# A change to a kernel

A Trainium2 kernel in raw Bass. Each change is traced through the code before it is run; then its result is given, and at the end why.

## The inputs

The reference program's inputs, by name, type and shape:

~~~text
L0_attn_x: float32 [4, 256, 512]
L0_attn_Wq: float32 [512, 512]
L0_attn_Wk: float32 [128, 512]
L0_attn_Wv: float32 [128, 512]
L0_attn_Wo: float32 [512, 512]
L0_ffn_W1: float32 [512, 2048]
L0_ffn_fc1_bias: float32 [2048]
L0_ffn_W2: float32 [2048, 512]
L0_ffn_fc2_bias: float32 [512]
L1_attn_w_qkv: float32 [768, 512]
L1_attn_b_qkv: float32 [768]
L1_attn_w_dense: float32 [512, 512]
L1_attn_b_dense: float32 [512]
L1_ffn_w12: float32 [1024, 512]
L1_ffn_b12: float32 [1024]
L1_ffn_w3: float32 [512, 512]
L1_ffn_b3: float32 [512]
~~~

## The kernel

This version passes the check below. Parts that the changes do not touch are left out, as marked.

~~~python
from contextlib import ExitStack
import numpy as np
import concourse.bass as bass
from concourse import mybir
F32 = mybir.dt.float32
F32R = mybir.dt.float32r
BF16 = mybir.dt.bfloat16
ALU = mybir.AluOpType
ACT = mybir.ActivationFunctionType
AX = mybir.AxisListType
P = 128
B, T, D = 4, 256, 512
HD = 16
NH, NKV = 32, 8
REP = NH // NKV
KT = D // P
QKV = (NH + 2 * NKV) * HD
S = 4
UH = NH // S
TT = T // P
NT = B * TT
HALF = B * T // 2
HT = HALF // P
ROWS = 96
MROW = 4 * HD
EPS = 1e-5
SCALES = (1.0 / 4.0, 1.0 / 16.0)
MASKED = -1e38
CHUNKS = (2048 // P, 512 // P)
ACC = (0, 1, 2, 6)
HID = (5, 4, 3, 7)
def attention_start(L):
    n0, u0 = B * L, B * S * L
    o = [("ln", n0), ("xn", n0, 0), ("xn", n0, 1), ("store_xn", n0)]
    for pair in (2, 0):
        o += [("qkv", n0, pair), ("store", n0, pair)]
    o += [("load_km", n0, 0), ("load_q", n0, 0), ("load_q", n0, 1),
          ("qkv", n0, 1), ("store", n0, 1), ("load_ke", n0, 0),
          ("stats", L, 1), ("ln", n0 + 1), ("stats", L, 2), ("v", n0), ("xn", n0 + 1, 0), ("xn", n0 + 1, 1), ("store_xn", n0 + 1),
          ("stats", L, 3), ("load_km", n0, 1), ("load_ke", n0, 1)]
    for pair, u in ((0, u0), (1, u0 + 1)):
        o += [("qkv", n0 + 1, pair), ("store", n0 + 1, pair)]
        o += [("m", u, i) for i in range(8)]
    k = o.index(("m", u0 + 1, 3))
    o = o[:k] + [("mt", u0), ("mrow", u0)] + o[k:] + [("load_q", n0, 2), ("load_q", n0, 3)]
    return [x for x in o if x[0] != "stats" or L == 0]
def attention_order(L):
    n0, u0, u1 = B * L, B * S * L, B * S * (L + 1)
    o = []
    for u in range(u0, u1):
        n, s = divmod(u, S)
        b = n - n0
        more = b < B - 1
        for i in range(8):
            if i == 0:
                if s == 0 and b > 0:
                    o += [("load_ke", n, 1), ("load_q", n, 3)]
                if s > 1 and more:
                    o += [("load_q", n + 1, s - 1)]
                if s == 2 and more:
                    o += [("load_km", n + 1, 1), ("load_ke", n + 1, 0)]
                if s > 0 and not more:
                    o += [("load_xf", L, s - 1)]
            o += [("st", u, i)]
            if u + 2 < u1:
                o += [("m", u + 2, i)]
            if i == 1 and u > u0:
                o += [("pv", u - 1, 1)]
            if i == 2 and s == 0 and b > 0:
                o += [("v", n)]
            if i == 2 and u + 1 < u1:
                o += [("mt", u + 1), ("mrow", u + 1)]
            if i == 3 and s == 1 and more:
                o += [("load_km", n + 1, 0), ("load_q", n + 1, 0)]
            if i in (2, 3, 4, 5) and u > u0:
                o += [("norm", u - 1, i - 2)]
            if i == 5:
                o += [("pv", u, 0)]
            if more and (s, i) == (0, 3):
                o += [("qkv", n + 1, 2), ("store", n + 1, 2)]
            if b > 0 and more and (s, i) == (0, 6):
                o += [("qkv", n + 1, 0), ("store", n + 1, 0)]
            if b > 0 and more and (s, i) == (2, 2):
                o += [("qkv", n + 1, 1), ("store", n + 1, 1)]
            if b > 0 and (s, i) in ((1, 1), (1, 4)):
                o += [("wo", n - 1, i // 4)]
            if b + 2 < B:
                if (s, i) == (2, 6):
                    o += [("ln", n + 2)]
                if (s, i) in ((3, 1), (3, 4)):
                    o += [("xn", n + 2, i // 4)]
                if (s, i) == (3, 4):
                    o += [("store_xn", n + 2)]
            if not more:
                for at, x in {(2, 3): ("up", 0), (2, 5): ("up", 1), (2, 7): ("down", 0)}.items():
                    if at == (s, i):
                        o += [("split", L) + x]
                if (s, i) == (3, 4):
                    o += [("up", L, 0)]
    o += [("load_xf", L, 3), ("pv", u1 - 1, 1)]
    o += [("norm", u1 - 1, k) for k in range(4)]
    last = [("hidden", L, 0), ("wo", n0 + B - 1, 0), ("wo", n0 + B - 1, 1)]
    return o + ([("up", L, 1)] + last if L == 0 else last + [("up", L, 1)])
def ffn_order(L):
    C = CHUNKS[L]
    o = []
    start = attention_start(1) if L == 0 else []
    for c in range(2 * C + 1):
        if c < 2 * C:
            if c > 1:
                o += [("up", L, c)]
            if c > 0:
                o += [("hidden", L, c)]
            if c + 2 < 2 * C:
                o += [("split", L, "up", c + 2)]
        late = [x for x in start if x[0] == "load_q" and x[2] > 1]
        if L == 0 and c >= 2 * C - 8:
            fills = [x for x in start if x not in late]
            k = c - (2 * C - 8)
            share = -(-len(fills) // 8)
            o += fills[share * k:share * k + share // 2]
        if c + 1 < 2 * C:
            o += [("split", L, "down", c + 1)]
        if c >= 1:
            if (c - 1) % C == 0:
                o += [("bias", L, (c - 1) // C)]
            o += [("down", L, c - 1)]
            if (c - 1) % C == C - 1:
                h = (c - 1) // C
                o += [("add", L, h)]
                o += [("stats", 1, h)] if L == 0 else [("out", h)]
        if L == 0 and c >= 2 * C - 8:
            o += fills[share * k + share // 2:share * k + share]
        if L == 0 and c == 2 * C - 1:
            o += late
        if L == 0 and 2 * C - 14 <= c < 2 * C - 10:
            o += [("split", 1, "attn", c - (2 * C - 14))]
    return o
def program_order():
    o = [("stats", 0, 0)]
    start = attention_start(0)
    k = start.index(("qkv", 0, 2))
    o += start[:k] + [("split", 0, "attn", 0), ("split", 0, "attn", 1)] + start[k:]
    k = o.index(("qkv", 1, 0))
    o = o[:k] + [("split", 0, "attn", 2), ("split", 0, "attn", 3)] + o[k:]
    for L in range(2):
        o += attention_order(L) + ffn_order(L)
    return o
def work_banks(order, wk):
    bank, before, last = {}, {}, {}
    beside, turn = False, 0
    for x in order:
        if x[0] == "mt" and x[1] % (B * S) == B * S - 1:
            beside = True
        if x == ("st", B * S, 0):
            beside = False
        if x in wk:
            if beside:
                k = 3 if x[0] == "mt" and x[1] % (B * S) == B * S - 1 else (3, 7)[turn % 2]
            else:
                k = 3 + turn % 3
            turn += 1
            bank[x], before[x] = k, last.get(k)
            last[k] = x
    return bank, before
def numbered(order, *kinds):
    return {x: k for k, x in enumerate(x for x in order if x[0] in kinds)}
def build(nc, x_in, attn_w, up_w, down_w, up_b, qkv_b, out_b, rope, out):
    order = program_order()
    wk = numbered(order, "m", "mt", "xn", "qkv", "v", "wo")
    cp = numbered(order, "xn", "qkv")
    sp = numbered(order, "split")
# ... lines 173 to 175 left out
    ups = numbered(order, "up")
    downs = numbered(order, "down")
    adds = numbered(order, "add")
    bank_of, before = work_banks(order, wk)
    units_done, hidden_done, count = {}, {}, {"pv": 0, "hidden": 0}
    for x in order:
        if x[0] == "hidden" or x[0] == "pv" and x[2] == 1:
            count[x[0]] += 1
        if x in wk:
            units_done[x], hidden_done[x] = count["pv"], count["hidden"]
    hips = {x: k for k, x in enumerate(x for x in order if x[0] == "qkv" and x[1] >= B)}
    qscr = nc.dram_tensor("q_parts", (2 * B, S, 2 * HD, UH * T), F32, kind="Internal").ap()
    kscr = nc.dram_tensor("k_parts", (2 * B, 4, HD, NKV * T), F32, kind="Internal").ap()
    xscr = nc.dram_tensor("xn_parts", (2, 2, P, 2 * KT, HALF), F32, kind="Internal").ap()
    with ExitStack() as ctx:
        def sb(name, shape, dt=F32):
            return ctx.enter_context(nc.sbuf_tensor(name, shape, dt))
        def sem(name):
            return ctx.enter_context(nc.semaphore(name))
        banks = ctx.enter_context(nc.psum_tensor("banks", [P, 8, 512], F32))
        x_res = sb("x_res", [P, NT, D])
        w_qkv = sb("w_qkv", [P, 2, KT, QKV], F32R)
        w_out = sb("w_out", [P, 2, S, D], F32R)
        raw = sb("raw", [P, 2, 1536])
        w_up = sb("w_up", [P, 2, 2, 1024], F32R)
        w_down = sb("w_down", [P, 2, 2, 512], F32R)
        xn = sb("xn", [P, TT, D])
        xnT = sb("xnT", [P, 2, KT, T], F32R)
# ... lines 204 to 247 left out
        raw_loaded = [sem(f"raw_loaded{k}") for k in range(2)]
        hi_split = sem("hi_split")
        lo_split = sem("lo_split")
# ... lines 251 to 254 left out
        wk_filled = sem("wk_filled")
        wk_copied = sem("wk_copied")
        wk_emptied = sem("wk_emptied")
# ... lines 258 to 266 left out
        o_turned = sem("o_turned")
# ... lines 268 to 271 left out
        ctx_lo = sem("ctx_lo")
# ... lines 273 to 277 left out
        xf_loaded = [sem(f"xf_loaded{k}") for k in range(2)]
        up_done = sem("up_done")
# ... lines 280 to 282 left out
        lo_done = sem("lo_done")
        bias_added = sem("bias_added")
        down_done = sem("down_done")
        added = sem("added")
        out_done = sem("out_done")
        def st_index(u, i):
            return 8 * u + i
        def unit(u):
            n, s = divmod(u, S)
            return n, s, s // 2
        def stores_in(layers, slot):
            return sum(k % 2 == slot for x, k in stg.items() if x[1] < B * layers)
        def work_bank(x):
            return bank_of[x]
        def last_fill(x, b):
            return [y for y in order[:order.index(x)] if bank_of.get(y) == b][-1]
        def stat_tiles(x):
            _, L, h = x
            w = TT if L == 0 else HT
            return range(w * h, w * h + w)
# ... lines 303 to 315 left out
        def wait_weights_free(eng, L, what, k):
            if what == "attn" and L == 1:
                eng.wait_ge(wk_filled, wk[("wo", B - 1, 1)] + 1)
            if what == "up" and L == 1 and k < 2:
                eng.wait_ge(down_done, 2 * CHUNKS[0])
            if what == "up" and ups[("up", L, k)] >= 2:
                eng.wait_ge(up_done, ups[("up", L, k)] - 1)
            if what == "down" and downs[("down", L, k)] >= 2:
                eng.wait_ge(down_done, downs[("down", L, k)] - 1)
        IDENT, ZEROED, ONES_V, M_ROWS, ALL_MADE = 2, 3, 5, 6, 13
        block = ctx.enter_context(nc.Block())
        @block.sync
        def _(sp_):
            for b in range(B):
                sp_.dma_start(x_res[:, TT * b:TT * b + TT, :],
                              x_in[b].rearrange("(t p) d -> p t d", p=P)).then_inc(x_loaded[b], 16)
            for dst, src in ((table[:, :, :], rope), (bias_qkv[:, :], qkv_b), (bias_up[:, :], up_b)):
                sp_.dma_start(dst, src).then_inc(c_loaded, 16)
            sp_.wait_ge(made, ZEROED)
            for row in (0, 32):
                sp_.dma_start(bias_raw[row:row + 2, :, :], out_b).then_inc(c_loaded, 16)
            for x in order:
                if x[0] == "store_xn":
                    n = x[1]
                    L, b = divmod(n, B)
                    sp_.wait_ge(wk_emptied, wk[("xn", n, 1)] + 1)
                    if n >= 1:
                        sp_.wait_ge(xn_stored, 16 * n)
                    sp_.dma_start(xscr[L, b // 2, :, :, (b % 2) * T:(b % 2) * T + T],
                                  xnT[:, :, :, :].rearrange("p h k t -> p (h k) t").bitcast(F32)).then_inc(xn_stored, 16)
                if x[0] == "store":
                    _, n, pair = x
                    k = stg[x]
                    if n < B:
                        sp_.wait_ge(wk_emptied, wk[("qkv", n, pair)] + 1)
                    else:
                        sp_.wait_ge(rot_lo, hips[("qkv", n, pair)] + 1)
                    if pair < 2:
                        for j in range(2):
                            dst = qscr[n, 2 * pair + j].rearrange("(h d) (g t) -> (d g) h t", h=2, g=UH)
                            sp_.dma_start(dst, stage[:, k % 2, :, j, :].bitcast(F32)).then_inc(staged[k % 2], 16)
                    else:
                        for j in range(2):
                            dst = kscr[n].rearrange("(h e) d (g t) -> e (d g) h t", e=2, g=NKV)[j]
                            sp_.dma_start(dst, stage[:, k % 2, :, 0, :].bitcast(F32)).then_inc(staged[k % 2], 16)
                if x[0] == "load_q":
                    _, n, s = x
                    k = stg[("store", n, s // 2)]
                    sp_.wait_ge(staged[k % 2], 32 * (k // 2 + 1))
                    if n % B:
                        sp_.wait_ge(st_filled, st_index(S * (n - 1) + s, 7) + 1)
                    elif n:
                        sp_.wait_ge(up_done, ups[("up", 0, (s // 2 + 1) * CHUNKS[0] - 1)] + 1)
                    for e in range(2):
                        sp_.dma_start(big[32 * e:32 * e + 32, s, :, :].rearrange("p g t -> p (g t)").bitcast(F32),
                                      qscr[n, s]).then_inc(q_loaded[s], 16)
                if x[0] in ("load_km", "load_ke"):
                    kind, n, f = x
                    k = stg[("store", n, 2)]
                    sp_.wait_ge(staged[k % 2], 32 * (k // 2 + 1))
                    g = slice(4 * f * T, (4 * f + 4) * T)
                    buf, done = (k_max, km_loaded[f]) if kind == "load_km" else (k_exp, ke_loaded[f])
                    if n and kind == "load_km":
                        sp_.wait_ge(wk_filled, wk[("m", S * (n - 1) + 2 * f + 1, 7)] + 1)
                    elif n:
                        sp_.wait_ge(st_filled, st_index(S * (n - 1) + 2 * f + 1, 7) + 1)
                    sp_.dma_start(buf[0:4 * HD, 4 * f:4 * f + 4, :].rearrange("p g t -> p (g t)").bitcast(F32),
                                  kscr[n].rearrange("q d x -> (q d) x")[:, g]).then_inc(done, 16)
                if x[0] == "mrow":
                    u = x[1]
                    n, s, f = unit(u)
                    sp_.wait_ge(wk_emptied, wk[("mt", u)] + 1)
                    sp_.dma_start(big[MROW:MROW + 1, s, :, :].bitcast(F32),
                                  max_t[:, u % 2, :].bitcast(F32)).then_inc(m_loaded[s], 16)
                if x[0] == "load_xf":
                    _, L, e = x
                    h, part = divmod(e, 2)
                    sp_.wait_ge(xn_stored, 16 * B * (L + 1))
                    sp_.wait_ge(st_filled, st_index(S * (B * L + B - 1) + e, 7) + 1)
                    for rows in (slice(0, 64), slice(64, P)):
                        sp_.dma_start(big[rows, e, :, :].rearrange("p g t -> p (g t)").bitcast(F32),
                                      xscr[L, h, rows, part * KT:part * KT + KT].rearrange("p k t -> p (k t)")
                                      ).then_inc(xf_loaded[h], 16)
                if x[0] == "out":
                    h = x[1]
                    for t in range(HT):
                        tile = HT * h + t
                        sp_.wait_ge(added, 4 * adds[("add", 1, h)] + t + 1)
                        sp_.dma_start(out[tile // TT, (tile % TT) * P:(tile % TT) * P + P, :],
                                      x_res[:, tile, :]).then_inc(out_done, 16)
            sp_.wait_ge(out_done, 16 * NT)
        @block.gpsimd
        def _(pool):
            def load(k, x):
                src, n, _ = piece(*x[1:])
                pool.dma_start(raw[:, k % 2, 0:n], src).then_inc(raw_loaded[k % 2], 16)
            pieces = [x for x in order if x[0] == "split"]
            load(0, pieces[0])
# ... lines 414 to 444 left out
            def in_order():
                pool.wait_ge(*last[0])
            for x in order:
                if x[0] == "split" and sp[x] + 2 < len(pieces):
                    pool.wait_ge(lo_split, sp[x] + 1)
                    load(sp[x] + 2, pieces[sp[x] + 2])
                if x[0] == "norm" and x[2] == 3:
# ... lines 452 to 455 left out
                    nc.gpsimd.tensor_tensor(ctxT[:, 1, s, :], o_t[:, :], ctxT[:, 0, s, :].bitcast(F32),
                                            ALU.subtract).then_inc(ctx_lo, 1)
                    last[0] = (ctx_lo, u + 1)
                if x[0] == "qkv" and x[1] >= B:
# ... lines 460 to 475 left out
        def _(pe):
            def work(x):
                k, y = bank_of[x], before[x]
                if y:
                    pe.wait_ge(wk_emptied, wk[y] + 1)
                if k == 7 and (not y or units_done[x] > units_done[y]):
                    pe.wait_ge(o_turned, units_done[x])
                if k in (4, 5) and y and hidden_done[x] > hidden_done[y]:
                    pe.wait_ge(lo_done, hidden_done[x])
                return k
            def three(out_ap, lhs, rhs, first, last, **kw):
                for j, (a, b_) in enumerate(((0, 0), (1, 0), (0, 1))):
                    mm = nc.tensor.matmul(out_ap, lhs(a), rhs(b_), start=first and j == 0, stop=last and j == 2, **kw)
                return mm
            pe.wait_ge(made, IDENT)
            for x in order:
                if x[0] == "xn":
                    _, n, t = x
                    k = work(x)
                    pe.wait_ge(ln_done, TT * n + t + 1)
                    for c in range(KT):
                        mm = nc.tensor.transpose(banks[:, k, c * P:c * P + P], xn[:, t, c * P:c * P + P], ident[:, :])
                    mm.then_inc(wk_filled, 1)
                if x[0] == "qkv":
                    _, n, pair = x
                    k = work(x)
                    pe.wait_ge(wk_emptied, wk[("xn", n, 1)] + 1)
                    pe.wait_ge(lo_split, sp[("split", n // B, "attn", 1)] + 1)
                    for j in range(2):
                        m = (2 * pair + j) * P
                        for c in range(KT):
                            mm = three(banks[:, k, j * T:j * T + T],
                                       lambda h: w_qkv[:, h, c, m:m + P], lambda h: xnT[:, h, c, :],
                                       c == 0, c == KT - 1)
                    mm.then_inc(wk_filled, 1)
                if x[0] == "v":
                    n = x[1]
                    k = work(x)
                    pe.wait_ge(wk_copied, cp[("qkv", n, 2)] + 1)
                    for t in range(TT):
                        mm = nc.tensor.transpose(banks[:, k, t * P:t * P + P], v_t[:, t * P:t * P + P], ident[:, :])
                    mm.then_inc(wk_filled, 1)
                if x[0] == "m":
                    _, u, i = x
# ... lines 520 to 533 left out
                    if n >= B:
                        diagonal = banks[:, k, :].rearrange("p (r t) -> p r t", r=2)[:, :, t * P:t * P + P]
                        mm = nc.tensor.matmul(diagonal, identb[:, :], mask_qk[:, None, :].to_broadcast([P, 2, P]),
                                              start=False, stop=True, skip_group_check=True)
                    mm.then_inc(wk_filled, 1)
                if x[0] == "mt":
                    u = x[1]
                    n, s, f = unit(u)
                    k = work(x)
                    pe.wait_ge(wk_emptied, wk[("m", u, 7)] + 1)
                    for t in range(TT):
                        mm = nc.tensor.transpose(banks[0:UH, k, t * P:t * P + P], neg_max[:, s, t, :], ident[:, :])
                    mm.then_inc(wk_filled, 1)
                if x[0] == "st":
                    _, u, i = x
# ... lines 549 to 564 left out
                    else:
# ... lines 566 to 569 left out
                        mm = nc.tensor.matmul(part[:, :, 0:P], identb[:, :], mask_kq[:, None, :].to_broadcast([P, 2, P]),
                                              start=False, stop=True, skip_group_check=True)
                    mm.then_inc(st_filled, 1)
                if x[0] == "pv":
                    _, u, t = x
                    n, s, f = unit(u)
                    pe.wait_ge(exp_done, st_index(u, 4 * t + 3) + 1)
                    if t == 0 and u >= 2:
                        pe.wait_ge(o_turned, u - 1)
                    if x == ("pv", B * S, 0):
                        pe.wait_ge(added, NT)
                    if x == ("pv", B * S + 1, 0):
                        pe.wait_ge(wk_emptied, wk[last_fill(x, 7)] + 1)
                    if t == 0 and s == 0:
                        pe.wait_ge(wk_emptied, wk[("v", n)] + 1)
                    for g in range(4):
                        o = banks[32 * g:32 * g + 32, 6 + u % 2, :]
# ... lines 587 to 589 left out
                            p_ = p_[:, 0:2 * P].rearrange("p (r t) -> p r t", r=2)
                        mm = nc.tensor.matmul(o, v_sb[:, t, 4 * f + g, :], p_, start=t == 0, stop=t == 1,
                                              skip_group_check=True)
                    mm.then_inc(pv_done, 1)
                if x[0] == "wo":
                    _, n, t = x
                    k = work(x)
                    pe.wait_ge(ctx_lo, S * (n + 1))
                    pe.wait_ge(lo_split, sp[("split", n // B, "attn", 3)] + 1)
                    for s in range(S):
                        mm = three(banks[:, k, :], lambda h: ctxT[:, h, s, t * P:t * P + P],
                                   lambda h: w_out[:, h, s, :], s == 0, s == S - 1)
                    mm.then_inc(wk_filled, 1)
                if x[0] == "up":
                    _, L, c = x
                    h = c // CHUNKS[L]
                    pe.wait_ge(lo_split, sp[("split", L, "up", c)] + 1)
                    if c % CHUNKS[L] == 0:
                        pe.wait_ge(xf_loaded[h], 64 * (L + 1))
                    hid_banks = [HID[c % 2]] if L == 0 else [HID[2 * (c % 2)], HID[2 * (c % 2) + 1]]
                    if c < 2:
                        for k in hid_banks:
                            pe.wait_ge(wk_emptied, wk[last_fill(x, k)] + 1)
                        if 7 in hid_banks:
                            pe.wait_ge(o_turned, B * S * (L + 1))
                    else:
                        pe.wait_ge(lo_done, ups[x] - 1)
                    xf = big[:, 2 * h:2 * h + 2, :, :].rearrange("p a g t -> p (a g t)").rearrange(
                        "p (h k t) -> p h k t", h=2, k=KT)
                    for j, k in enumerate(hid_banks):
                        for q in range(KT):
                            mm = three(banks[:, k, :],
                                       lambda e: w_up[:, c % 2, e, (j * KT + q) * P:(j * KT + q) * P + P],
                                       lambda e: xf[:, e, q, :], q == 0, q == KT - 1)
                    mm.then_inc(up_done, 1)
                if x[0] == "bias":
                    _, L, h = x
                    if h == 0:
                        pe.wait_ge(exp_done, 8 * B * S * (L + 1))
                        pe.wait_ge(o_turned, B * S * (L + 1))
                    else:
                        pe.wait_ge(added, 4 * (2 * L + h))
                    pe.wait_ge(bias_split, 1)
                    for t in range(HT):
                        nc.tensor.matmul(banks[:, ACC[t], :], ones[:, :], bias_out[:, L, :],
                                         start=True, stop=False, skip_group_check=True)
                if x[0] == "down":
                    _, L, c = x
                    pe.wait_ge(lo_split, sp[("split", L, "down", c)] + 1)
                    pe.wait_ge(lo_done, downs[x] + 1)
                    for t in range(HT):
                        mm = three(banks[:, ACC[t], :], lambda h: hid_part[L][h][:, c % 2, t * P:t * P + P],
                                   lambda h: w_down[:, c % 2, h, :], False, c % CHUNKS[L] == CHUNKS[L] - 1,
                                   skip_group_check=True)
                    mm.then_inc(down_done, 1)
        @block.scalar
        def _(act):
            copies = 0
            for x in order:
                if x[0] == "split":
                    k = sp[x]
                    _, n, parts = piece(*x[1:])
                    act.wait_ge(raw_loaded[k % 2], 16 * (k // 2 + 1))
                    wait_weights_free(act, *x[1:])
                    nc.scalar.copy(parts[0], raw[:, k % 2, 0:n]).then_inc(hi_split, 1)
                if x[0] == "stats":
                    k = stt[x]
# ... lines 657 to 660 left out
                if x[0] == "xn":
                    _, n, t = x
                    act.wait_ge(wk_filled, wk[x] + 1)
                    if n and t == 0:
                        act.wait_ge(wk_filled, max(wk[("qkv", n - 1, j)] for j in range(3)) + 1)
                        act.wait_ge(xn_stored, 16 * n)
                    nc.scalar.copy(xnT[:, 0, :, t * P:t * P + P],
                                   banks[:, work_bank(x), :].rearrange("p (k t) -> p k t", k=KT)).then_inc(wk_copied, 1)
                if x[0] == "qkv":
                    _, n, pair = x
                    k = stg[("store", n, pair)]
                    w = 2 if pair < 2 else 1
                    bank = banks[:, work_bank(x), :].rearrange("p (j t) -> p j t", j=2)
                    act.wait_ge(wk_filled, wk[x] + 1)
                    if n < B:
                        if k >= 2:
                            act.wait_ge(staged[k % 2], 32 * (k // 2))
                        ins = nc.scalar.copy(stage[:, k % 2, 0, 0:w, :], bank[:, 0:w, :])
                    else:
                        if hips[x]:
                            act.wait_ge(rot_cos, hips[x])
                            act.wait_ge(wk_emptied, wk[next(y for y, k_ in hips.items() if k_ == hips[x] - 1)] + 1)
                        for j in range(w):
                            ins = nc.scalar.activation(qkv_v[:, j, :], bank[:, j, :], ACT.Identity,
                                                       bias=bias_qkv[:, 2 * pair + j:2 * pair + j + 1])
                    if pair == 2:
                        if n % B:
                            act.wait_ge(wk_filled, wk[("v", n - 1)] + 1)
                        elif n:
                            act.wait_ge(wk_filled, wk[("v", n - 1)] + 1)
                        if n < B:
                            ins = nc.scalar.copy(v_t[:, :], bank[:, 1, :])
# ... lines 693 to 699 left out
                if x[0] == "st":
# ... lines 701 to 707 left out
                    if x == ("st", B * S, 0):
                        act.wait_ge(lo_done, 2 * CHUNKS[0])
                    if u:
                        act.wait_ge(pv_done, 2 * (u - 1) + t + 1)
# ... lines 712 to 714 left out
                if x[0] == "norm" and x[2] == 3:
# ... lines 716 to 718 left out
                    if n and s == 0:
                        act.wait_ge(wk_filled, wk[("wo", n - 1, 1)] + 1)
                    nc.scalar.copy(ctxT[:, 0, s, :], o_t[:, :]).then_inc(ctx_hi, 1)
                if x[0] == "hidden":
                    _, L, c = x
                    k = ups[("up", L, c)]
                    hid_hi = hid_part[L][0]
                    act.wait_ge(up_done, k + 1)
                    act.wait_ge(c_loaded, 80)
                    cc = c % CHUNKS[L]
# ... lines 729 to 733 left out
                    if L == 0:
                        bias = bias_up[:, cc:cc + 1]
                        if k >= 2:
                            act.wait_ge(down_done, k - 1)
                            act.wait_ge(lo_done, k - 1)
                        nc.scalar.activation(hid_hi[:, c % 2, :], banks[:, HID[c % 2], :], ACT.Gelu_apprx_tanh,
                                             bias=bias).then_inc(hi_done, 1)
                        nc.scalar.activation(hid_f[:, c % 2, :], banks[:, HID[c % 2], :], ACT.Gelu_apprx_tanh,
                                             bias=bias).then_inc(full_done, 1)
                    else:
                        act.wait_ge(lo_done, k - 1)
# ... lines 745 to 752 left out
            def link(ins):
                steps[0] += 1
                ins.then_inc(stat_steps, 1)
                dve.wait_ge(stat_steps, steps[0])
# ... lines 757 to 905 left out
_PERM_HEAD = [[4 * (4 * (s // 2) + g) + 2 * (s % 2) + r for g in range(4) for r in range(2)] for s in range(S)]
def _layouts(i):
    def q_rows(head_row):
        return np.array([head_row(_PERM_HEAD[s][h]) + d for s in range(S) for d in range(HD) for h in range(UH)])
    def kd(base):
        return np.array([base(g) + d for d in range(HD) for g in range(NKV)])
    def gd(base):
        return np.array([base(g) + d for g in range(NKV) for d in range(HD)])
    def by_part(w):
        return w.T.reshape(KT, P, -1).transpose(1, 0, 2)
# ... lines 916 to 923 left out
    attn = [np.concatenate([by_part(w).reshape(P, -1), o.reshape(P, -1)], 1) for w, o in zip((w0, w1), outs)]
# ... lines 925 to 940 left out
def kernel(**inputs):
    import concourse.bacc as _bacc
    from concourse.bass_utils import run_bass_kernel_spmd as _run
    nc = _bacc.Bacc("TRN2", target_bir_lowering=False, num_devices=1)
    arrays = _layouts({k: np.asarray(v) for k, v in inputs.items()})
    a = {k: nc.dram_tensor(f"in_{k}", v.shape, F32, kind="ExternalInput").ap() for k, v in arrays.items()}
    out = nc.dram_tensor("out", (B, T, D), F32, kind="ExternalOutput").ap()
    build(nc, a["x"], [a["attn0"], a["attn1"]], [a["up0"], a["up1"]], [a["down0"], a["down1"]],
          a["up_b"], a["qkv_b"], a["out_b"], a["rope"], out)
    r = _run(nc, [{f"in_{k}": v for k, v in arrays.items()}], core_ids=[0])
    return r.results[0]["out"]
~~~

## The check

Each version is built for the chip and then run in the instruction-level simulator with its race detector on. The run must end, and the outputs must be finite and agree with the reference within bounds. A version can fail by a data race, a semaphore race, a deadlock, NaN or inf, wrong values, a read of memory that it has not written, or a refusal by the build. The simulator fills memory that was never written with NaN and refuses most reads of bytes that still belong to an earlier tile.

## Change 1, to the kernel above

~~~diff
--- before.py
+++ after.py
@@ -28,22 +28,72 @@
 MASKED = -1e38
 CHUNKS = (2048 // P, 512 // P)
 ACC = (0, 1, 2, 6)
+BESIDE = 9
 HID = (5, 4, 3, 7)
+def parts(x):
+    count = KT * (x[1] + 1) if x[0] == "up" else 4
+    return [("part", x, p) for p in range(count - 1)] + [x]
+def woven(main, side, ahead=0):
+    o, done = [], 0
+    for k, x in enumerate(main):
+        o.append(x)
+        want = len(side) * max(k + 1 - ahead, 0) // (len(main) - ahead)
+        o += side[done:want]
+        done = want
+    return o
 def attention_start(L):
     n0, u0 = B * L, B * S * L
     o = [("ln", n0), ("xn", n0, 0), ("xn", n0, 1), ("store_xn", n0)]
     for pair in (2, 0):
-        o += [("qkv", n0, pair), ("store", n0, pair)]
+        o += parts(("qkv", n0, pair)) + [("store", n0, pair)]
     o += [("load_km", n0, 0), ("load_q", n0, 0), ("load_q", n0, 1),
-          ("qkv", n0, 1), ("store", n0, 1), ("load_ke", n0, 0),
-          ("stats", L, 1), ("ln", n0 + 1), ("stats", L, 2), ("v", n0), ("xn", n0 + 1, 0), ("xn", n0 + 1, 1), ("store_xn", n0 + 1),
-          ("stats", L, 3), ("load_km", n0, 1), ("load_ke", n0, 1)]
+          ("stats", L, 1), ("ln", n0 + 1)] + parts(("qkv", n0, 1)) + [("store", n0, 1), ("load_ke", n0, 0),
+          ("xn", n0 + 1, 0), ("xn", n0 + 1, 1), ("store_xn", n0 + 1), ("stats", L, 2), ("v", n0)]
     for pair, u in ((0, u0), (1, u0 + 1)):
-        o += [("qkv", n0 + 1, pair), ("store", n0 + 1, pair)]
-        o += [("m", u, i) for i in range(8)]
-    k = o.index(("m", u0 + 1, 3))
+        proj = parts(("qkv", n0 + 1, pair)) + [("store", n0 + 1, pair)]
+        ms = [("m", u, i) for i in range(8)]
+        o += woven(ms, proj) if L == 0 else proj + ms
+        if pair == 0:
+            o += [("stats", L, 3), ("load_km", n0, 1), ("load_ke", n0, 1)]
+    k = o.index(("m", u0 + 1, 2))
     o = o[:k] + [("mt", u0), ("mrow", u0)] + o[k:] + [("load_q", n0, 2), ("load_q", n0, 3)]
     return [x for x in o if x[0] != "stats" or L == 0]
+def beside_units(n, L):
+    b = n - B * L
+    more = b < B - 1
+    at = {(s, i): [] for s in range(S) for i in range(8)}
+    def place(s, i, steps):
+        for k, x in enumerate(steps):
+            place_at = (s + (i + k) // 8, (i + k) % 8)
+            at[place_at].append(x)
+        return place_at
+    def project(s, i, pair):
+        end = place(s, i, parts(("qkv", n + 1, pair)))
+        at[end].append(("store", n + 1, pair))
+    if b > 0:
+        place(0, 2, [("v", n)])
+    if more:
+        project(0, 2, 2)
+        if b > 0:
+            place(0, 0, parts(("qkv", n + 1, 0))[2:])
+            at[0, 1].append(("store", n + 1, 0))
+            project(2, 2, 1)
+    if b > 0:
+        place(0, 6, parts(("wo", n - 1, 0)))
+        place(1, 1, parts(("wo", n - 1, 1)))
+    if b + 2 < B:
+        at[2, 6].append(("ln", n + 2))
+        at[3, 1].append(("xn", n + 2, 0))
+        at[3, 4] += [("xn", n + 2, 1), ("store_xn", n + 2)]
+        place(3, 6, parts(("qkv", n + 2, 0))[:2])
+    if not more:
+        at[2, 3].append(("split", L, "up", 0))
+        at[2, 5].append(("split", L, "up", 1))
+        at[2, 7].append(("split", L, "down", 0))
+        place(3, 0, parts(("up", L, 0)))
+        if L == 0:
+            place(3, 4, parts(("up", L, 1)))
+    return at
 def attention_order(L):
     n0, u0, u1 = B * L, B * S * L, B * S * (L + 1)
     o = []
@@ -51,6 +101,8 @@
         n, s = divmod(u, S)
         b = n - n0
         more = b < B - 1
+        if s == 0:
+            beside = beside_units(n, L)
         for i in range(8):
             if i == 0:
                 if s == 0 and b > 0:
@@ -66,8 +118,6 @@
                 o += [("m", u + 2, i)]
             if i == 1 and u > u0:
                 o += [("pv", u - 1, 1)]
-            if i == 2 and s == 0 and b > 0:
-                o += [("v", n)]
             if i == 2 and u + 1 < u1:
                 o += [("mt", u + 1), ("mrow", u + 1)]
             if i == 3 and s == 1 and more:
@@ -76,92 +126,75 @@
                 o += [("norm", u - 1, i - 2)]
             if i == 5:
                 o += [("pv", u, 0)]
-            if more and (s, i) == (0, 3):
-                o += [("qkv", n + 1, 2), ("store", n + 1, 2)]
-            if b > 0 and more and (s, i) == (0, 6):
-                o += [("qkv", n + 1, 0), ("store", n + 1, 0)]
-            if b > 0 and more and (s, i) == (2, 2):
-                o += [("qkv", n + 1, 1), ("store", n + 1, 1)]
-            if b > 0 and (s, i) in ((1, 1), (1, 4)):
-                o += [("wo", n - 1, i // 4)]
-            if b + 2 < B:
-                if (s, i) == (2, 6):
-                    o += [("ln", n + 2)]
-                if (s, i) in ((3, 1), (3, 4)):
-                    o += [("xn", n + 2, i // 4)]
-                if (s, i) == (3, 4):
-                    o += [("store_xn", n + 2)]
-            if not more:
-                for at, x in {(2, 3): ("up", 0), (2, 5): ("up", 1), (2, 7): ("down", 0)}.items():
-                    if at == (s, i):
-                        o += [("split", L) + x]
-                if (s, i) == (3, 4):
-                    o += [("up", L, 0)]
+            o += beside[s, i]
     o += [("load_xf", L, 3), ("pv", u1 - 1, 1)]
     o += [("norm", u1 - 1, k) for k in range(4)]
-    last = [("hidden", L, 0), ("wo", n0 + B - 1, 0), ("wo", n0 + B - 1, 1)]
-    return o + ([("up", L, 1)] + last if L == 0 else last + [("up", L, 1)])
+    o += [("hidden", L, 0), ("wo", n0 + B - 1, 0), ("wo", n0 + B - 1, 1)]
+    return o + ([("up", L, 1)] if L == 1 else [])
 def ffn_order(L):
     C = CHUNKS[L]
-    o = []
-    start = attention_start(1) if L == 0 else []
+    first = 2 * C - BESIDE
+    cut = L == 0
+    o, late = [], []
     for c in range(2 * C + 1):
+        part = []
+        cut = L == 0 and c >= first
         if c < 2 * C:
             if c > 1:
-                o += [("up", L, c)]
+                part += parts(("up", L, c)) if cut else [("up", L, c)]
             if c > 0:
-                o += [("hidden", L, c)]
+                part += [("hidden", L, c)]
             if c + 2 < 2 * C:
-                o += [("split", L, "up", c + 2)]
-        late = [x for x in start if x[0] == "load_q" and x[2] > 1]
-        if L == 0 and c >= 2 * C - 8:
-            fills = [x for x in start if x not in late]
-            k = c - (2 * C - 8)
-            share = -(-len(fills) // 8)
-            o += fills[share * k:share * k + share // 2]
-        if c + 1 < 2 * C:
-            o += [("split", L, "down", c + 1)]
+                part += [("split", L, "up", c + 2)]
         if c >= 1:
             if (c - 1) % C == 0:
-                o += [("bias", L, (c - 1) // C)]
-            o += [("down", L, c - 1)]
+                part += [("bias", L, (c - 1) // C)]
+            part += parts(("down", L, c - 1)) if cut else [("down", L, c - 1)]
             if (c - 1) % C == C - 1:
                 h = (c - 1) // C
-                o += [("add", L, h)]
-                o += [("stats", 1, h)] if L == 0 else [("out", h)]
-        if L == 0 and c >= 2 * C - 8:
-            o += fills[share * k + share // 2:share * k + share]
-        if L == 0 and c == 2 * C - 1:
-            o += late
-        if L == 0 and 2 * C - 14 <= c < 2 * C - 10:
-            o += [("split", 1, "attn", c - (2 * C - 14))]
+                part += [("add", L, h)]
+                part += [("stats", 1, h)] if L == 0 else [("out", h)]
+        if c + 1 < 2 * C:
+            part += [("split", L, "down", c + 1)]
+        if L == 0 and first - 6 <= c < first - 2:
+            part += [("split", 1, "attn", c - (first - 6))]
+        if cut:
+            late += part
+        else:
+            o += part
+    if L == 0:
+        start = attention_start(1)
+        tail = [x for x in start if x[0] == "load_q" and x[2] > 1]
+        o += woven(late, [x for x in start if x not in tail]) + tail
     return o
 def program_order():
     o = [("stats", 0, 0)]
     start = attention_start(0)
-    k = start.index(("qkv", 0, 2))
+    k = start.index(("part", ("qkv", 0, 2), 0))
     o += start[:k] + [("split", 0, "attn", 0), ("split", 0, "attn", 1)] + start[k:]
-    k = o.index(("qkv", 1, 0))
+    k = o.index(("m", 0, 0))
     o = o[:k] + [("split", 0, "attn", 2), ("split", 0, "attn", 3)] + o[k:]
     for L in range(2):
         o += attention_order(L) + ffn_order(L)
     return o
 def work_banks(order, wk):
-    bank, before, last = {}, {}, {}
-    beside, turn = False, 0
-    for x in order:
-        if x[0] == "mt" and x[1] % (B * S) == B * S - 1:
+    bank, before, last, taken = {}, {}, {}, set()
+    beside, recent = False, [3, 4, 5, 7]
+    for step in order:
+        x = step[1] if step[0] == "part" else step
+        if step[0] == "mt" and step[1] % (B * S) == B * S - 1:
             beside = True
-        if x == ("st", B * S, 0):
+        if step == ("st", B * S, 0):
             beside = False
-        if x in wk:
-            if beside:
-                k = 3 if x[0] == "mt" and x[1] % (B * S) == B * S - 1 else (3, 7)[turn % 2]
-            else:
-                k = 3 + turn % 3
-            turn += 1
+        if x in wk and x not in bank:
+            k = [k for k in recent if k in ((3, 7) if beside else (3, 4, 5)) and k not in taken][0]
+            recent.remove(k)
+            recent.append(k)
             bank[x], before[x] = k, last.get(k)
             last[k] = x
+            taken.add(k)
+        if step in wk:
+            taken.remove(bank[step])
     return bank, before
 def numbered(order, *kinds):
     return {x: k for k, x in enumerate(x for x in order if x[0] in kinds)}
@@ -181,8 +214,10 @@
     for x in order:
         if x[0] == "hidden" or x[0] == "pv" and x[2] == 1:
             count[x[0]] += 1
-        if x in wk:
-            units_done[x], hidden_done[x] = count["pv"], count["hidden"]
+        y = x[1] if x[0] == "part" else x
+        if y in wk and y not in units_done:
+            units_done[y], hidden_done[y] = count["pv"], count["hidden"]
+    in_parts = {x for x in order if x[0] == "part"}
     hips = {x: k for k, x in enumerate(x for x in order if x[0] == "qkv" and x[1] >= B)}
     qscr = nc.dram_tensor("q_parts", (2 * B, S, 2 * HD, UH * T), F32, kind="Internal").ap()
     kscr = nc.dram_tensor("k_parts", (2 * B, 4, HD, NKV * T), F32, kind="Internal").ap()
@@ -327,6 +362,8 @@
         @block.sync
         def _(sp_):
             for b in range(B):
+                if b == 2:
+                    sp_.wait_ge(raw_loaded[1], 16)
                 sp_.dma_start(x_res[:, TT * b:TT * b + TT, :],
                               x_in[b].rearrange("(t p) d -> p t d", p=P)).then_inc(x_loaded[b], 16)
             for dst, src in ((table[:, :, :], rope), (bias_qkv[:, :], qkv_b), (bias_up[:, :], up_b)):
@@ -488,7 +525,15 @@
                     mm = nc.tensor.matmul(out_ap, lhs(a), rhs(b_), start=first and j == 0, stop=last and j == 2, **kw)
                 return mm
             pe.wait_ge(made, IDENT)
-            for x in order:
+            for step in order:
+                x = step[1] if step[0] == "part" else step
+                count = len(parts(x)) if x[0] in ("qkv", "wo", "up", "down") else 1
+                cut = ("part", x, 0) in in_parts
+                part = step[2] if step[0] == "part" else count - 1 if cut else None
+                opens, closes = part in (0, None), part in (count - 1, None)
+                def mine(groups):
+                    w = len(groups) // count
+                    return groups if part is None else groups[part * w:part * w + w]
                 if x[0] == "xn":
                     _, n, t = x
                     k = work(x)
@@ -498,16 +543,17 @@
                     mm.then_inc(wk_filled, 1)
                 if x[0] == "qkv":
                     _, n, pair = x
-                    k = work(x)
-                    pe.wait_ge(wk_emptied, wk[("xn", n, 1)] + 1)
-                    pe.wait_ge(lo_split, sp[("split", n // B, "attn", 1)] + 1)
-                    for j in range(2):
+                    k = work(x) if opens else work_bank(x)
+                    if opens:
+                        pe.wait_ge(wk_emptied, wk[("xn", n, 1)] + 1)
+                        pe.wait_ge(lo_split, sp[("split", n // B, "attn", 1)] + 1)
+                    for j, c in mine([(j, c) for j in range(2) for c in range(KT)]):
                         m = (2 * pair + j) * P
-                        for c in range(KT):
-                            mm = three(banks[:, k, j * T:j * T + T],
-                                       lambda h: w_qkv[:, h, c, m:m + P], lambda h: xnT[:, h, c, :],
-                                       c == 0, c == KT - 1)
-                    mm.then_inc(wk_filled, 1)
+                        mm = three(banks[:, k, j * T:j * T + T],
+                                   lambda h: w_qkv[:, h, c, m:m + P], lambda h: xnT[:, h, c, :],
+                                   c == 0, c == KT - 1)
+                    if closes:
+                        mm.then_inc(wk_filled, 1)
                 if x[0] == "v":
                     n = x[1]
                     k = work(x)
@@ -593,35 +639,38 @@
                     mm.then_inc(pv_done, 1)
                 if x[0] == "wo":
                     _, n, t = x
-                    k = work(x)
-                    pe.wait_ge(ctx_lo, S * (n + 1))
-                    pe.wait_ge(lo_split, sp[("split", n // B, "attn", 3)] + 1)
-                    for s in range(S):
+                    k = work(x) if opens else work_bank(x)
+                    if opens:
+                        pe.wait_ge(ctx_lo, S * (n + 1))
+                        pe.wait_ge(lo_split, sp[("split", n // B, "attn", 3)] + 1)
+                    for s in mine(range(S)):
                         mm = three(banks[:, k, :], lambda h: ctxT[:, h, s, t * P:t * P + P],
                                    lambda h: w_out[:, h, s, :], s == 0, s == S - 1)
-                    mm.then_inc(wk_filled, 1)
+                    if closes:
+                        mm.then_inc(wk_filled, 1)
                 if x[0] == "up":
                     _, L, c = x
                     h = c // CHUNKS[L]
-                    pe.wait_ge(lo_split, sp[("split", L, "up", c)] + 1)
-                    if c % CHUNKS[L] == 0:
-                        pe.wait_ge(xf_loaded[h], 64 * (L + 1))
                     hid_banks = [HID[c % 2]] if L == 0 else [HID[2 * (c % 2)], HID[2 * (c % 2) + 1]]
-                    if c < 2:
-                        for k in hid_banks:
-                            pe.wait_ge(wk_emptied, wk[last_fill(x, k)] + 1)
-                        if 7 in hid_banks:
-                            pe.wait_ge(o_turned, B * S * (L + 1))
-                    else:
-                        pe.wait_ge(lo_done, ups[x] - 1)
+                    if opens:
+                        pe.wait_ge(lo_split, sp[("split", L, "up", c)] + 1)
+                        if c % CHUNKS[L] == 0:
+                            pe.wait_ge(xf_loaded[h], 64 * (L + 1))
+                        if c < 2:
+                            for k in hid_banks:
+                                pe.wait_ge(wk_emptied, wk[last_fill(x, k)] + 1)
+                            if 7 in hid_banks:
+                                pe.wait_ge(o_turned, B * S * (L + 1))
+                        else:
+                            pe.wait_ge(lo_done, ups[x] - 1)
                     xf = big[:, 2 * h:2 * h + 2, :, :].rearrange("p a g t -> p (a g t)").rearrange(
                         "p (h k t) -> p h k t", h=2, k=KT)
-                    for j, k in enumerate(hid_banks):
-                        for q in range(KT):
-                            mm = three(banks[:, k, :],
-                                       lambda e: w_up[:, c % 2, e, (j * KT + q) * P:(j * KT + q) * P + P],
-                                       lambda e: xf[:, e, q, :], q == 0, q == KT - 1)
-                    mm.then_inc(up_done, 1)
+                    for j, q in mine([(j, q) for j in range(L + 1) for q in range(KT)]):
+                        mm = three(banks[:, hid_banks[j], :],
+                                   lambda e: w_up[:, c % 2, e, (j * KT + q) * P:(j * KT + q) * P + P],
+                                   lambda e: xf[:, e, q, :], q == 0, q == KT - 1)
+                    if closes:
+                        mm.then_inc(up_done, 1)
                 if x[0] == "bias":
                     _, L, h = x
                     if h == 0:
@@ -635,13 +684,15 @@
                                          start=True, stop=False, skip_group_check=True)
                 if x[0] == "down":
                     _, L, c = x
-                    pe.wait_ge(lo_split, sp[("split", L, "down", c)] + 1)
-                    pe.wait_ge(lo_done, downs[x] + 1)
-                    for t in range(HT):
+                    if opens:
+                        pe.wait_ge(lo_split, sp[("split", L, "down", c)] + 1)
+                        pe.wait_ge(lo_done, downs[x] + 1)
+                    for t in mine(range(HT)):
                         mm = three(banks[:, ACC[t], :], lambda h: hid_part[L][h][:, c % 2, t * P:t * P + P],
                                    lambda h: w_down[:, c % 2, h, :], False, c % CHUNKS[L] == CHUNKS[L] - 1,
                                    skip_group_check=True)
-                    mm.then_inc(down_done, 1)
+                    if closes:
+                        mm.then_inc(down_done, 1)
         @block.scalar
         def _(act):
             copies = 0
~~~

### Trace

1. The diff, hunk by hunk.
 - New `BESIDE`, `parts`, `woven`: order lists.
 - `attention_start`: `qkv` cut into four parts; `stats`, `v`, `xn` moved; `mt` of the first unit at index 2 instead of 3.
 - `beside_units` and `attention_order`: `qkv`, `wo`, `up` parts spread over (s, i) places; `("up", 0, 1)` moved to (3, 4).
 - `ffn_order`, `program_order`: the last nine layer-0 chunks woven with layer 1's start; splits moved.
 - `work_banks`: least-recently-used choice among PSUM banks 3, 4, 5, 7, with `taken`. The rule that fixed `mt` of the last unit to bank 3 is removed.
 - `build`: `units_done` and `hidden_done` taken at the first part.
 - sync: one wait on `raw_loaded[1]`.
 - PE: `opens`, `closes`, `mine` for `qkv`, `wo`, `up`, `down`; the increments move to the closing part.

2. Are parts numbered consistently? `numbered` sees only whole tuples, since a part's first field is "part". The final element of `parts(x)` is x itself, so `wk[x]` is the closing position, where `if closes: mm.then_inc(wk_filled, 1)` sits. Between the first part and the close, other fills such as `m` may close; each increments in closing order. The PE completes matmuls in program order, so counts match.

3. Does `mine` cover every group? `qkv`: 8 groups, count 4, w = 2: part 0 gives (0,0),(0,1); part 3 gives (1,2),(1,3). `wo`: 4 over 4. `up` L0: 4 over 4; `up` L1: count 8, groups 8. `down`: HT = 4 over 4. `parts(("qkv", n+1, 0))[2:]` for b = 1, 2 pairs with `[:2]` placed at (3, 6) for b = 0, 1, n + 2 being the same batch. Every part is issued. An uncut step has `part` None, so it opens and closes at once.

4. Is `start` clearing harmful when groups interleave in a bank? `taken` holds a bank from first to last part, so no second wk fill enters. In `qkv`, the j = 1 group's first matmul clears the bank's written-bits while j = 0 is already complete; the PSUM page of the Trainium skill says bits, not data, are cleared. That order is kept.

5. xnT reuse: `("qkv", n+2, 0)` opens at (3, 6) after `("xn", n+2, 1)` at (3, 4). The `qkv` steps of n + 1 have closed: pair 1 at (2, 5) for b = 1, all by (0, 5) for b = 0. ACT's `max(wk[("qkv", n - 1, j)] ...)` wait guards the overwrite. Nothing is wrong here.

6. `("up", 0, 1)` opens at (3, 4) of batch 3. It needs `xf_loaded[0]` at 64: e = 0 and e = 1 are loaded at s = 1 and s = 2, four DMAs of 16. The weights come from `("split", 0, "up", 1)` at (2, 5). Bank HID[1] = 4; the last fill of bank 4 lies before unit 14's `mt`, as later fills take 3 or 7. `last_fill` uses the index of the closing part, and no fill of bank 4 falls between. No cycle appears.

7. The sync wait: `sp_.wait_ge(raw_loaded[1], 16)` before x_res batch 2. The Pool's second load should be in lines left out after `load(0, pieces[0])`. The next load into that slot waits `lo_split` at 2, which follows ACT's own wait at 16, so only the first load can reach 16. The Pool's first loads do not depend on x_res in any printed line. This closes subject to the unseen second load.

8. Bank choice, layer 0. `recent` starts as [3, 4, 5, 7]. Outside `beside` only 3, 4, 5 qualify. First fill, `xn` 0: bank 3, `recent` = [4, 5, 7, 3]. Second: 4, [5, 7, 3, 4]. Third: 5, [7, 3, 4, 5]. From there 7 is never removed, so it stays in front of every other bank.

9. The first step with `beside` set is `("mt", 15)`, placed at unit 14, i = 2 (`mt` of u + 1). `beside = True` is assigned before the choice, so candidates are (3, 7) in `recent` order. Bank 7 is first. Is 7 taken? It has never been used. So `("mt", 15)` goes to bank 7, where the old code said `k = 3 if x[0] == "mt" and ...`.

10. What does the PE then wait for? In `work`: `if k == 7 and (not y or ...)` with y = `last.get(7)` = None, so `pe.wait_ge(o_turned, units_done[x])`. `units_done[("mt", 15)]` counts `("pv", u, 1)` entries ahead of it. Unit 14 at i = 1 holds `("pv", 13, 1)`, so units 0 to 13 count: 14. The PE stops until unit 13's output has been turned.

11. Who raises `o_turned` to 14? The raising lines are left out. `pv` of unit u waits `o_turned` at u - 1 before reusing bank 6 + u % 2, so the increment follows the read of a unit's output out of PSUM. GpSimd cannot access PSUM, as the Trainium skill's PSUM page states, and the printed ACT `norm` handling only copies `o_t` at step 3. That leaves VectorE, in the `norm` steps. In the order, unit 14 at i = 2 has: `("st", 14, 2)`, `("mt", 15)`, `("mrow", 15)`, `("norm", 13, 0)`. All four `norm` steps of unit 13 (i = 2 to 5) come after `("mt", 15)`.

12. What does VectorE do at `("mt", 15)`? The sync engine's `mrow` waits `wk_emptied` at `wk[("mt", u)] + 1`. For `xn`, ACT signals `wk_copied`, leaving `wk_emptied` to VectorE; a counter compared with positions in one list needs its increments in that order. So VectorE empties bank 7 into `max_t` after waiting for `wk_filled`, before starting `("norm", 13, 0)`. VectorE's queue is strict FIFO on the Trainium skill's PSUM page, and its sequencer waits in program order.

13. The cycle: the PE waits before the `mt` transposes for `o_turned` = 14; VectorE waits for those transposes through `wk_filled`; the increment of `o_turned` lies behind that wait on VectorE. Nothing else raises `o_turned`. ACT and sync then stall too: `mrow` 15 waits for `wk_emptied`.

14. Could `o_turned` be raised at the `pv` step itself, which precedes `mt`? Then no cycle would exist. The printed order gives each unit four separate `norm` steps after `("pv", u, 1)`, and `o_t` is complete at step 3, so turning belongs there; the removed rule that kept this one `mt` out of bank 7 agrees. In the old bank choice, a bank-7 fill first came with `wo` of batch 3, after all `norm` steps of unit 15, so its wait was never circular.

15. Layer 1 repeats it: by `("mt", 31)` the many fills of 3, 4 and 5 have left 7 ahead of 3 again, and `units_done[x] > units_done[y]` holds. Layer 0 meets it first. Other beside fills: `wo` 3,0 takes 3 and `wo` 3,1 takes 7, after all norms. During layer 1's start, `units_done` no longer grows, so no further circular wait arises.

16. Weighing. Part numbering, group coverage, xnT reuse and the early `up` closed on printed lines. The bank of `("mt", 15)` is certain, and its wait for 14 is certain; only the place of the `o_turned` increment is unprinted. The forecast is a hang at unit 14 of layer 0, on every schedule, with the PE and VectorE waiting on each other.

Verdict before the run: it deadlocks (chance of passing: 10 in 100).

### Result

The version deadlocked.

~~~text
DeadlockException: Deadlock detected!
simulate(): machine quiescent with 5 timeline(s) still parked — deadlock:
  Core 0: PE waits for DVE, DVE waits for PE.
  Core 0: PE is stuck at I-2244 (EventSemaphore, just before kernel.py:591): o_turned (Sem137) is 13 and must be >= 14. DVE I-7552 (StreamTranspose, kernel.py:912) would add 1, but comes 3 instructions after I-7548, where DVE is stuck; 18 more instructions would add to it.
  Core 0: DVE is stuck at I-7548 (EventSemaphore, just before kernel.py:905): wk_filled (Sem116) is 173 and must be >= 174. PE I-2246 (Matmult, kernel.py:591) would add 1, but comes 2 instructions after I-2244, where PE is stuck; 178 more instructions would add to it.
  Core 0: ACT is stuck at I-5746 (EventSemaphore, just before kernel.py:764): st_filled (Sem134) is 115 and must be >= 116. PE I-2248 (Matmult, kernel.py:610) would add 1, but comes 3 instructions after I-2244, where PE is stuck; 140 more instructions would add to it.
  Core 0: PL is stuck at I-571 (DMACopy, kernel.py:448): lo_split (Sem111) is 4 and must be >= 5. DVE I-7556 (TensorTensor, kernel.py:813) would add 1, but comes 5 instructions after I-7548, where DVE is stuck; 83 more instructions would add to it.
  Core 0: SP is stuck at I-253 (DMACopy, kernel.py:425): wk_emptied (Sem118) is 173 and must be >= 174. DVE I-7549 (TensorCopy, kernel.py:905) would add 1, but comes 1 instruction after I-7548, where DVE is stuck; 178 more instructions would add to it.
~~~

## Trying a fix

Steps 9 to 13 already found this. PE holds at `o_turned` 13 of 14 before `("mt", 15)` in bank 7, while DVE holds at `wk_filled` 173 of 174, ahead of its StreamTranspose. The repair must keep this `mt`, and its twin 31, in bank 3.

~~~diff
--- before.py
+++ after.py
@@ -188,5 +188,7 @@
             beside = False
         if x in wk and x not in bank:
-            k = [k for k in recent if k in ((3, 7) if beside else (3, 4, 5)) and k not in taken][0]
+            last_mt = x[0] == "mt" and x[1] % (B * S) == B * S - 1
+            allowed = (3,) if last_mt else (3, 7) if beside else (3, 4, 5)
+            k = [k for k in recent if k in allowed and k not in taken][0]
             recent.remove(k)
             recent.append(k)
~~~

At `mt` 15 and 31 no cut `qkv` or `wo` is open, so bank 3 is not in `taken`. Bank 7 is then first filled by `wo` 0 of batch 3, after every `norm` of unit 15, so its wait for 16 is met. `last_fill` still finds bank 7 before layer 1. The woven layer-1 start now runs for the first time, and left-out VectorE and Pool lines may hide a second fault there. Passing is more likely than not. Chance of passing: 82 in 100.

The patched version passed the check.

The pass confirms that the bank choice was the fault and that the woven layer-1 start runs to the end; the patched version was not run on a chip. The patch cures both `mt` steps and gives up only their free choice of bank. In the text before the patch, "The repair must keep this `mt`" in bank 3 is too strong: `if k == 7` ties the `o_turned` wait to bank 7 alone.

## Why change 1 failed

In-order engines cannot pass semaphore waits that form a circle: a fill may wait only for increments that no engine holds back behind that same fill. This follows from the code and the message. Before the change, `k = 3 if x[0] == "mt"` kept these two fills out of the bank that carries the extra wait. A chip would likely hang too (not run).

The trace in hindsight. The verdict was right, by the real cause. Steps 9 to 13 decided it: bank 7 for `("mt", 15)`, the wait for 14, and VectorE's order.

Step 6 is loose in "unit 14's `mt`". It holds for the `mt` listed in unit 14, which is `("mt", 15)`. It does not hold for `("mt", 14)`, which stands in unit 13 ahead of five `m` fills of unit 15, at least one of them in bank 4.

Steps 11, 12 and 14 inferred the `o_turned` increment and the `mt` copy, whose lines are left out; the message confirms both on DVE. Step 16 is therefore false in "only": the place of the `mt` copy and of its `wk_filled` wait was unprinted too. Step 7 rested on an unseen second load; the patched version keeps that wait and passes, which settles it.

The repeat at `("mt", 31)` in step 15 is the same fault. It was never reached, and the patched version removes it.

To carry over. When a fixed bank assignment is replaced by a least-recently-used choice, find every step that can get a special bank, and check that no increment its extra wait needs is held back, directly or through other engines, behind a wait for that step.
